# A change to a kernel

A Trainium2 kernel in raw Bass. Each change is traced through the code before it is run; then its result is given, and at the end why.

## The inputs

The reference program's inputs, by name, type and shape:

~~~text
x: float32 [32, 64, 256]
ctx_2048: float32 [32, 64, 256]
mask_BxS2_bf1: bool [32, 64]
L0_xattn_ln1_w: float32 [256]
L0_xattn_ln1_b: float32 [256]
L0_xattn_q_w: float32 [256, 256]
L0_xattn_q_b: float32 [256]
L0_xattn_k_w: float32 [256, 256]
L0_xattn_k_b: float32 [256]
L0_xattn_v_w: float32 [256, 256]
L0_xattn_v_b: float32 [256]
L0_xattn_cproj_w: float32 [256, 256]
L0_xattn_cproj_b: float32 [256]
L0_xattn_ln2_w: float32 [256]
L0_xattn_ln2_b: float32 [256]
L0_xattn_fc_w: float32 [256, 1024]
L0_xattn_fc_b: float32 [1024]
L0_xattn_proj_w: float32 [1024, 256]
L0_xattn_proj_b: float32 [256]
~~~

## The kernel

This version passes the check below. Parts that the changes do not touch are left out, as marked.

~~~python
from contextlib import ExitStack
import numpy as np
import concourse.bass as bass
from concourse import mybir
F32 = mybir.dt.float32
F32R = mybir.dt.float32r
BF16 = mybir.dt.bfloat16
U8 = mybir.dt.uint8
ALU = mybir.AluOpType
ACT = mybir.ActivationFunctionType
AX = mybir.AxisListType
P = 128
B, S, D, H = 32, 64, 256, 16
HD = D // H
INNER = 4 * D
N = B * S
KC = D // P
MB = INNER // P
GT = 256
TT = GT // P
# ... lines 21 to 37 left out
COLS = {"ln1_w": 0, "ln1_b": 2, "q_b": 4, "k_b": 6, "v_b": 8, "ln2_w": 10, "ln2_b": 12, "fc_b": 14,
        "q_b0": 14 + MB, "k_b0": 16 + MB}
N_COLS = 18 + MB
TILE = 32
QUADS = P // TILE
class Group:
    def __init__(self, j, c):
        self.j, self.c = j, c
        self.slot = c % 2
    def count(self, per_group, k=0):
        const = per_group * self.c + k
        if isinstance(self.j, int):
            return 2 * per_group * self.j + const
        return self.j * (2 * per_group) + const
    def loads(self, per_load, before=0):
        const = per_load * (self.c // 2 + 1 - before)
        if isinstance(self.j, int):
            return per_load * self.j + const
        return self.j * per_load + const
    def stacks(self, per_group, before=0):
        return per_group * ((self.c + 1) // 2 - before)
    def start(self):
        return self.count(GT)
def wait(eng, sem, value):
    if isinstance(value, int) and value <= 0:
        return
    eng.wait_ge(sem, value)
def build(nc, x, ctx_t, mask, cols, cproj_b, proj_b, q_w0, k_w0, q_w, k_w, v_w, cproj_w, fc_w, proj_w, out):
# ... lines 66 to 69 left out
    with ExitStack() as stack:
# ... lines 71 to 77 left out
        w_raw = {n: sb(f"w_raw_{n}", [P, KC, D]) for n in names}
        w_hi = {n: sb(f"w_hi_{n}", [P, KC, D], F32R) for n in names}
        w_lo = {n: sb(f"w_lo_{n}", [P, KC, D], F32R) for n in names}
        fc_raw = sb("fc_raw", [P, KC, INNER])
        fc_hi = sb("fc_hi", [P, KC, INNER], F32R)
        fc_lo = sb("fc_lo", [P, KC, INNER], F32R)
# ... lines 84 to 86 left out
        col = sb("col", [P, N_COLS])
        q_bias = sb("q_bias", [P, KC])
# ... lines 89 to 98 left out
        c_bias = sb("c_bias", [P, D])
        cb_rows = sb("cb_rows", [P, D])
# ... lines 101 to 111 left out
        ctx_in = [sb(f"ctx_in{s}", [P, KC, GT]) for s in range(2)]
        ctx_hi = sb("ctx_hi", [P, KC, GT], F32R)
        ctx_lo = sb("ctx_lo", [P, KC, GT], F32R)
# ... lines 115 to 139 left out
        hb = [sb(f"hb{s}", [P, TT, D]) for s in range(2)]
# ... lines 141 to 144 left out
        z2 = sb("z2", [P, TT, D])
        z2_hi = sb("z2_hi", [P, KC, GT], F32R)
        z2_lo = sb("z2_lo", [P, KC, GT], F32R)
        gelu = fc_raw[:].rearrange("p k (m t) -> p (k m) t", t=GT)
# ... lines 149 to 153 left out
        w_raw["q0"] = lent[:, 1536:2048].rearrange("p (k d) -> p k d", k=KC)
        w_raw["k0"] = lent[:, 2048:2560].rearrange("p (k d) -> p k d", k=KC)
        vb_rep = lent[:, 2560:2816].rearrange("p (k t) -> p k t", k=KC)
        mask0 = lent[:, 2816:3072]
        for i, n in enumerate(("q0", "k0")):
            w_hi[n] = proj_hi[:, KC * i:KC * i + KC, :]
            w_lo[n] = proj_hi[:, KC * (2 + i):KC * (2 + i) + KC, :]
        y = [sb(f"y{s}", [P, TT, D]) for s in range(2)]
        front = psum("front", [P, QUADS, 512])
        bank0 = front[:, 0, :].rearrange("p (k t) -> p k t", k=2)
        bank1 = front[:, 1, :].rearrange("p (k t) -> p k t", k=2)
        scores = front[:, 2:4, :]
        quads = [front[:, 2 - 2 * p:4 - 2 * p, :].rearrange("p a (e c) -> p (a e) c", e=2) for p in range(TT)]
        bank4 = psum("bank4", [P, 2, 256])
        bank5 = psum("bank5", [P, 2, 256])
# ... lines 169 to 175 stand in the diff
        cb_loaded = sem("cb_loaded")
        pb_loaded = sem("pb_loaded")
        mask_loaded = sem("mask_loaded")
        x_loaded = [sem(f"x_loaded{s}") for s in range(3)]
        ctx_loaded = [sem(f"ctx_loaded{s}") for s in range(2)]
        stacked = [sem(f"stacked{s}") for s in range(2)]
        n_stacked = [sem(f"n_stacked{p}") for p in range(TT)]
# ... lines 183 to 192 left out
        w_high = {n: sem(f"w_high_{n}") for n in ("q", "k", "v", "c", "fc", "proj")}
        w_split = {n: sem(f"w_split_{n}") for n in ("q", "k", "v", "c", "fc", "proj")}
        for n in ("q0", "k0"):
            w_loaded[n], w_high[n], w_split[n] = sem(f"w_loaded_{n}"), sem(f"w_high_{n}"), sem(f"w_split_{n}")
# ... lines 197 to 206 left out
        bias_summed = sem("bias_summed")
        bias_ready = sem("bias_ready")
# ... lines 209 to 227 left out
        n_kept = sem("n_kept")
# ... lines 229 to 235 left out
        hid_made = sem("hid_made")
# ... lines 237 to 245 left out
        q_left = sem("q_left")
# ... lines 247 to 253 left out
        ctx_split = sem("ctx_split")
# ... lines 255 to 261 left out
        block = stack.enter_context(nc.Block())
        def ctx_parts(a):
            return (z2_hi, z2_lo) if a.c == 1 else (ctx_hi, ctx_lo)
        def in_tiles(ap):
            return ap.rearrange("p (t w) -> p t w", t=TT)
        def k_bank(a):
            return bank4 if a.c == 1 else bank0
        def q_bank(a):
            return bank5 if a.c == 1 else bank1
        def hid_bank(g, p):
            return bank5[:, p, :] if g.c == 0 else (bank1, bank5)[p][:, 0, :]
        def late(g):
            return isinstance(g.j, int) and g.count(1) >= G - 2
        def is_last(g):
            return late(g) and g.count(1) == G - 1
        def fc_bank(g, m):
            return (bank5, bank6)[m % 2] if late(g) else (bank4, bank5)[m % 2]
        def mlp_out(g, t):
            if is_last(g) and t:
                return bank7[:, 0, :, :].rearrange("p k t -> p (k t)")
            return (bank4 if late(g) else bank6)[:, t, :]
# ... lines 283 to 291 left out
        def _(sp):
            def stack_mask(g):
                sp.dma_start(k_stack[g.slot][MASK_ROW:MASK_ROW + 1].rearrange("r h t m w -> r h (t m w)"),
                             mask_rows[g.c:g.c + 1].rearrange("r t m w -> r (t m w)").unsqueeze(1)
                             .broadcast_to([1, H // KC, KC * GT])) \
                  .then_inc(stacked[g.slot], 16)
            def stack_parts(g):
                for k in range(PARTS):
                    sp.wait_ge((k_lead, k_second, k_third)[k], g.count(1))
                    sp.wait_ge((q_lead, q_second, q_third)[k], g.count(1))
                    for n in range(SLOTS):
                        if max(K_SLOTS[n], Q_SLOTS[n]) == k:
                            k_at, q_at = K_SLOTS[n], PARTS + Q_SLOTS[n]
                            sp.dma_start(stack_kq[g.slot][n:MASK_ROW:SLOTS]
# ... lines 306 to 308 left out
                              .then_inc(stacked[g.slot], 16)
# ... lines 310 to 331 left out
            def store(c):
                sp.wait_ge(y_made, c.count(1, 1))
                sp.dma_start(out_rows[:, bass.ds(c.count(TT), TT), :], y[c.slot][:]).then_inc(stored[c.slot], 16)
# ... lines 335 to 342 left out
            def load_x(g):
                wait(sp, z_made, g.count(1, -2))
                wait(sp, xb_made, g.count(1, -2))
                sp.dma_start(x_in[g.c % 3][:], x_rows[:, bass.ds(g.count(TT), TT), :]).then_inc(x_loaded[g.c % 3], 16)
            def load_ctx(g):
                wait(sp, ctx_split, g.count(1, -1))
                sp.dma_start(ctx_in[g.slot][:],
                             ctx_v[:, :, bass.ds(g.start(), GT)]).then_inc(ctx_loaded[g.slot], 16)
            def load_w(name, dst, w):
                sp.dma_start(dst[:], w.rearrange("(k p) n -> p k n", p=P)).then_inc(w_loaded[name], 16)
            def load_row(dst, v, loaded):
                sp.dma_start(dst[:], v.rearrange("(a n) -> a n", a=1).broadcast_to([P, D])).then_inc(loaded, 16)
            load_x(Group(0, 0))
            load_w("q0", w_raw["q0"], q_w0)
            sp.dma_start(col[:], cols[:, :]).then_inc(col_loaded, 16)
            sp.dma_start(mask0_u8[:], mask.rearrange("(a t) -> a t", a=1)[:, 0:GT].broadcast_to([P, GT])) \
              .then_inc(mask0_loaded, 16)
            load_w("v", w_raw["v"], v_w)
# ... lines 361 to 369 left out
            for t in range(TT):
                sp.wait_ge(y_made, last.count(1, 1 + t))
                sp.dma_start(out_rows[:, last.count(TT, t), :], y[last.slot][:, t, :]).then_inc(stored[last.slot], 16)
# ... lines 373 to 375 left out
        def _(pool):
            gp = nc.gpsimd
            gp.memset(ident[:], 0.0).then_inc(idents_zeroed, 1)
            gp.memset(ident_b[:], 0.0).then_inc(idents_zeroed, 1)
            gp.memset(power[:], -0.5)
            gp.memset(one_rows[:], 1.0).then_inc(one_rows_set, 1)
            pool.wait_ge(idents_zeroed, 2)
            for t in (ident, ident_b):
                gp.affine_select(out=t[:], in_=t[:], compare_op=ALU.not_equal, fill=1.0, base=0,
                                 pattern=[[-1, P]], channel_multiplier=1).then_inc(idents_ready, 1)
# ... lines 386 to 393 stand in the diff
                gp.tensor_tensor(rs1[:], ve1[:], power[:], ALU.pow).then_inc(rs1_made, 1)
            def x_and_bias(a):
                pool.wait_ge(x_loaded[a.c % 3], 16 * (a.c // 3 + 1))
                pool.wait_ge(bias_ready, 2)
                wait(pool, hid_made, a.count(2, -2))
                gp.tensor_tensor(xb[a.slot][:], x_in[a.c % 3][:],
                                 c_bias[:].unsqueeze(1).broadcast_to([P, TT, D]), ALU.add).then_inc(xb_made, 1)
            def rest_of_w(name):
                pool.wait_ge(w_high[name], 1)
                gp.tensor_tensor(w_lo[name][:], w_raw[name][:], w_hi[name][:].bitcast(F32),
                                 ALU.subtract).then_inc(w_split[name], 1)
            def third_k(a):
                third(a, "k", k_second, k_third)
            def third_q(a):
                third(a, "q", q_second, q_third)
            def first_step(c, b):
                for n in n0_parts:
                    gp.memset(n[:], 0.0)
                for bd in v_bd:
                    gp.memset(bd[:], 0.0).then_inc(v_zeroed, 1)
                pool.wait_ge(idents_ready, 2)
                pool.wait_ge(v_zeroed, 2)
                for n in n0_parts:
                    gp.memset(n[:, :, 2 * 2 * KC:2 * 2 * KC + 1], 1.0).then_inc(n0_set, 1)
                scale_1(c)
                pool.wait_ge(mask0_loaded, 16)
                gp.tensor_scalar(mask0[:], mask0_u8[:], 1.0, -MASKED, ALU.subtract, ALU.mult).then_inc(mask0_made, 1)
                pool.wait_ge(mask0_made, 1)
                pool.wait_ge(tables_made, 3)
                for w in range(2):
                    gp.tensor_scalar(sel[:, 0, :, w, :], mask0[:].rearrange("p (b k) -> p b k", k=S),
                                     row_of[:, 4 * KC:4 * KC + 1], pair_of[:, w:w + 1], ALU.mult,
                                     ALU.add).then_inc(sel_made, 1)
# ... lines 427 to 440 stand in the diff
                x_and_bias(b)
                pool.wait_ge(w_high["proj"], 1)
                gp.tensor_tensor(proj_lo[:], proj_raw[:], proj_hi[:].bitcast(F32),
                                 ALU.subtract).then_inc(w_split["proj"], 1)
                third_k(a)
                third_q(a)
# ... lines 447 to 451 left out
                rest_of_ctx(Group(0, 3))
                rest_of_o(b, 1)
                row_scale(b, 0)
                row_scale(b, 1)
            def full_step(a, b, c, ahead=True):
                third_k(a)
# ... lines 458 to 464 left out
                if ahead:
                    rest_of_ctx(Group(a.j, a.c + 1))
                rest_of_o(b, 1)
                row_scale(b, 0)
                row_scale(b, 1)
# ... lines 470 to 481 left out
            def third(g, n, second, made):
                pool.wait_ge(second, g.count(1))
                wait(pool, stacked[g.slot], g.stacks(16 * LOADS, before=1))
                gp.tensor_tensor(part[n, 2][g.slot][:], rest[n][:], part[n, 1][g.slot][:],
                                 ALU.subtract).then_inc(made, 1)
            def row_scale(g, p):
                pool.wait_ge(var2_made, g.count(2, p + 1))
                gp.tensor_tensor(rs2[:, p:p + 1], ve2[:, p:p + 1], power[:, 0:1], ALU.pow).then_inc(rs2_made, 1)
            def keep_hidden(g, p):
                pool.wait_ge(hid_made, g.count(2, p + 1))
                if p == 0:
                    wait(pool, y_made, g.count(1, -1))
                pool.wait_ge(pb_loaded, 16)
                gp.tensor_tensor(hb[g.slot][:, p, :], hid[:, p, :], pb_rows[:], ALU.add).then_inc(hb_made, 1)
            def rest_of_o(g, p):
                pool.wait_ge(o_high, g.count(2, p + 1))
                wait(pool, projected, g.count(2, p))
                gp.tensor_tensor(o_lo[:], o[:], o_hi[:].bitcast(F32), ALU.subtract).then_inc(o_split, 1)
            run_steps(pool, first_step, second_step, full_step, last_attention, last_mlp)
        @block.scalar
        def _(act):
            sc = nc.scalar
            def fetch_table(func):
                sc.activation(table_scratch[:], one_rows[0:1, 0:1], func)
            def lead(g, n, made, bank, bias, first):
                act.wait_ge(made, g.count(1, 1))
                wait(act, stacked[g.slot], g.stacks(16 * LOADS, before=1))
# ... lines 509 to 512 left out
            def second(g, n, left, made):
                act.wait_ge(left, g.count(1))
                sc.copy(part[n, 1][g.slot][:], rest[n][:]).then_inc(made, 1)
            def keep_maxima(g, p):
                act.wait_ge(n_turned, g.count(2, p + 1))
                wait(act, n_stacked[p], g.count(16, -16))
                sc.copy(n_t[p][:], n_t_ps1 if g.c == 1 else n_t_ps).then_inc(n_kept, 1)
            def stack_maxima(g, p):
                act.wait_ge(n_kept, g.count(2, p + 1))
# ... lines 522 to 524 left out
            def exp(g, p):
                wait(act, weighed, g.count(2, p - 1))
                for s in range(2):
                    act.wait_ge(shifted, g.count(4, 2 * p + s + 1))
                    sc.activation(probs[p][:, 4 * s:4 * s + 4, :, :],
                                  scores[:, s, :].rearrange("p (h b q) -> p h b q", h=4, b=2),
                                  ACT.Exp, scale=SCALE).then_inc(exped, 1)
            def o_lead(g, p):
                act.wait_ge(o_made, g.count(2, p + 1))
                wait(act, projected, g.count(2, p))
                sc.copy(o_hi[:], o[:]).then_inc(o_high, 1)
# ... lines 536 to 543 left out
            def high_of_ctx(a):
                act.wait_ge(ctx_loaded[a.slot], a.loads(16))
# ... lines 546 to 548 left out
            def high_of_z2(c):
# ... lines 550 to 552 left out
                wait(act, fc_made, c.count(4))
                high(z2_hi, bank0, z2_high)
            def keep_v(a, zeroed=False):
                act.wait_ge(v_made, a.count(1, 1))
                if zeroed:
                    act.wait_ge(v_zeroed, 2)
                wait(act, weighed, a.count(2, -2))
                for b in range(2):
                    for par in range(2):
                        last = sc.copy(
                            v_bd[a.slot][S * par:S * par + S, :, :, par, :]
                            .rearrange("p (t b) h d -> p t b h d", b=2)[:, :, b, :, :],
                            bank6[S * b:S * b + S, :, :].rearrange("p t (h w d) -> p t h w d", w=2,
                                                                   d=HD)[:, :, :, par, :])
                last.then_inc(v_kept, 1)
            def high_of_z(a):
                act.wait_ge(z_turned, a.count(1, 1))
                wait(act, q_made, a.count(1))
# ... lines 571 to 575 left out
            def second_k(a):
                second(a, "k", k_left, k_second)
# ... lines 578 to 583 left out
            def scaled_high(name, dst, src, scale, chunks=range(KC)):
                for k in chunks:
                    sc.activation(dst[:, k, :], src[:, k, :], ACT.Copy,
                                  scale=col[:, COLS[scale] + k:COLS[scale] + k + 1]).then_inc(w_high[name], 1)
            def half_of_tables():
                act.wait_ge(mask0_made, 1)
                act.wait_ge(tables_made, 3)
                for w in range(2):
                    sc.activation(sel[:, 1, :, w, :], mask0.rearrange("p (b k) -> p b k", k=S), ACT.Identity,
                                  scale=row_of[:, 4 * KC:4 * KC + 1], bias=pair_of[:, 2 + w:3 + w]).then_inc(sel_made, 1)
            def keep_q(c):
                act.wait_ge(q_made, c.count(1, 1))
                act.wait_ge(bias_ready, 1)
                for m in range(KC):
                    last = sc.activation(q_f[:, m, :], bank1[:, m, :], ACT.Identity, bias=q_bias0[:, m:m + 1])
                last.then_inc(q_kept, 1)
            def keep_first_maxima(c, p):
                act.wait_ge(n_turned, c.count(2, p + 1))
                sc.copy(n0_t[p][:], n0_ps[p]).then_inc(n_kept, 1)
            def first_exp(c, p):
                wait(act, weighed, c.count(2, p - 1))
                for a in range(2):
                    act.wait_ge(shifted, c.count(4, 2 * p + a + 1))
                    sc.activation(probs[p][:].rearrange("p (m i) b q -> p i m (b q)", m=KC)[:, 2 * a:2 * a + 2, :, :],
                                  quads[p][:, 2 * a:2 * a + 2, :].rearrange("p i (m c) -> p i m c", m=KC),
                                  ACT.Exp, scale=SCALE).then_inc(exped, 1)
            def first_step(c, b):
                act.dma_start(ctx_in[0][:], ctx_v[:, :, 0:GT]).then_inc(ctx_loaded[0], 16)
                act.dma_start(w_raw["k0"], k_w0.rearrange("(k p) n -> p k n", p=P)).then_inc(w_loaded["k0"], 16)
                act.wait_ge(one_rows_set, 1)
                fetch_table(ACT.Exp)
                high_of_ctx(c)
                act.wait_ge(w_loaded["k0"], 16)
                high(w_hi["k0"], w_raw["k0"], w_high["k0"])
                act.wait_ge(w_loaded["q0"], 16)
                act.wait_ge(col_loaded, 16)
                scaled_high("q0", w_hi["q0"], w_raw["q0"], "ln1_w")
                high_of_z(c)
                act.wait_ge(w_loaded["v"], 16)
                high(w_hi["v"], w_raw["v"], w_high["v"])
                half_of_tables()
                keep_q(c)
# ... lines 626 to 654 stand in the diff
                keep_v(b, zeroed=True)
                high_of_z(a)
                act.wait_ge(bias_ready, 3)
                chunk(c, 0)
                act.wait_ge(w_loaded["proj"], 16)
                high(proj_hi, proj_raw, w_high["proj"])
                keep_maxima(b, 0)
# ... lines 662 to 668 left out
                second_k(a)
                chunk(c, 3)
                second_q(a)
                keep_v(a)
                fetch_table(ACT.Exp)
                exp(b, 0)
                exp(b, 1)
                o_lead(b, 0)
                high_of_ctx(Group(0, 3))
                o_lead(b, 1)
# ... lines 679 to 681 left out
            def full_step(a, b, c, ahead=True):
                fetch_table(ACT.Exp)
# ... lines 684 to 726 left out
        def _(dve):
            ve = nc.vector
            def rest_of_w(name):
                dve.wait_ge(w_high[name], 1)
                ve.tensor_tensor(w_lo[name][:], w_raw[name][:], w_hi[name][:].bitcast(F32),
                                 ALU.subtract).then_inc(w_split[name], 1)
            def rest_of_scaled(name, lo, raw, hi, scale, chunks=range(KC)):
                for k in chunks:
                    dve.wait_ge(w_high[name], k + 1)
                    ve.scalar_tensor_tensor(lo[:, k, :], raw[:, k, :],
                                            col[:, COLS[scale] + k:COLS[scale] + k + 1],
                                            hi[:, k, :].bitcast(F32), ALU.mult,
                                            ALU.subtract).then_inc(w_split[name], 1)
            def first_maxima(c, p):
                dve.wait_ge(scored, c.count(2, p + 1))
                dve.wait_ge(n0_set, 2)
                ve.reduce_max(mx[p][:].rearrange("p (i j) -> p i j", i=QUADS),
                              quads[p].rearrange("p i (j k) -> p i j k", k=S),
                              AX.X).then_inc(maxed, 1)
                dve.wait_ge(maxed, c.count(2, p + 1))
                lead, rest = [n0_parts[p][:, :, 0:2 * 2 * KC].rearrange("p i (j w) -> p i j w", w=2)[:, :, :, w]
                              for w in range(2)]
                m = mx[p][:].rearrange("p (i j) -> p i j", i=QUADS)
                ve.tensor_scalar(lead, m, -1.0, None, ALU.mult).then_inc(n_lead, 1)
                dve.wait_ge(n_lead, c.count(2, p + 1))
                ve.scalar_tensor_tensor(rest, m, -1.0, lead, ALU.mult, ALU.subtract).then_inc(n_split, 1)
            def carry_wait():
                ve.memset(wait_carrier[:], 0.0)
            def maxima(g, p):
# ... lines 756 to 759 left out
                wait(dve, n_turned, g.count(2, p - 1))
                lead, rest = [n_parts[p][:, :, k, :] for k in range(N_PARTS)]
                m = mx[p][:].rearrange("p (w i) -> p w i", w=2)
                ve.tensor_scalar(lead, m, -1.0, None, ALU.mult).then_inc(n_lead, 1)
                dve.wait_ge(n_lead, g.count(2, p + 1))
                ve.scalar_tensor_tensor(rest, m, -1.0, lead, ALU.mult, ALU.subtract).then_inc(n_split, 1)
            def hidden(g, p):
                dve.wait_ge(projected, g.count(2, p + 1))
                dve.wait_ge(xb_made, g.count(1, 1))
                wait(dve, hb_made, g.count(2, p - 1))
                ve.tensor_tensor(hid[:, p, :], hid_bank(g, p), xb[g.slot][:, p, :], ALU.add).then_inc(hid_made, 1)
                dve.wait_ge(hid_made, g.count(2, p + 1))
                ve.bn_stats(st2[:, p, :], hid[:, p, :]).then_inc(st2_made, 1)
            def variance2(g, p):
# ... lines 774 to 777 left out
                ve.tensor_scalar(ve2[:, p:p + 1], mv2[:, p, 1:2], EPS, None, ALU.add).then_inc(var2_made, 1)
            def normal2(g, p):
                dve.wait_ge(rs2_made, g.count(2, p + 1))
                wait(dve, z2_turned, g.count(1))
                ve.tensor_scalar(z2[:, p, :], hid[:, p, :], mv2[:, p, 0:1], rs2[:, p:p + 1],
                                 ALU.subtract, ALU.mult).then_inc(z2_made, 1)
            def left(g, n, lead, bank, bias, second, rest_made):
                dve.wait_ge(lead, g.count(1))
                wait(dve, second, g.count(1, -1))
# ... lines 787 to 790 left out
            def outputs(g, p):
                dve.wait_ge(weighed, g.count(2, p + 1))
                ve.reciprocal(recip[:], bank7[:, 1, :, :]).then_inc(recip_made, 1)
                dve.wait_ge(recip_made, g.count(2, p + 1))
                wait(dve, o_split, g.count(2, p))
                ve.tensor_tensor(o[:], bank7[:, 0, :, :], recip[:], ALU.mult).then_inc(o_made, 1)
            def output(c):
                dve.wait_ge(mlp_made, c.count(1, 1))
                dve.wait_ge(hb_made, c.count(2, 2))
                wait(dve, stored[c.slot], c.loads(16, before=1))
                bank = bank4 if late(c) else bank6
                ve.tensor_tensor(y[c.slot][:], bank[:], hb[c.slot][:], ALU.add).then_inc(y_made, 1)
            def parts_of(g, m):
                dve.wait_ge(gelued, g.count(4, m + 1))
                wait(dve, mlp_made, g.count(1))
                ve.tensor_copy(g_hi[:, 2 * m:2 * m + 2, :], gelu[:, 2 * m:2 * m + 2, :]).then_inc(g_high, 1)
                dve.wait_ge(g_high, g.count(4, m + 1))
                ve.tensor_tensor(g_lo[:, 2 * m:2 * m + 2, :], gelu[:, 2 * m:2 * m + 2, :],
                                 g_hi[:, 2 * m:2 * m + 2, :].bitcast(F32), ALU.subtract).then_inc(g_split, 1)
            def stats1(a):
                dve.wait_ge(x_loaded[a.c % 3], 16 * (a.c // 3 + 1))
                for t in range(TT):
                    last = ve.bn_stats(st1[:, t, :], x_in[a.c % 3][:, t, :])
                last.then_inc(st1_made, 1)
            def variance1(a):
                dve.wait_ge(st1_made, a.count(1, 1))
                carry_wait()
                for t in range(TT):
                    last = ve.bn_aggr(mv1[:, t, :], st1[:, t, :])
                last.then_inc(mv1_made, 1)
                dve.wait_ge(mv1_made, a.count(1, 1))
                ve.tensor_scalar(ve1[:], mv1[:, :, 1], EPS, None, ALU.add).then_inc(var1_made, 1)
            def normal1(a):
                dve.wait_ge(rs1_made, a.count(1, 1))
                wait(dve, z_turned, a.count(1))
# ... lines 826 to 829 left out
            def left_k(a):
                left(a, "k", k_lead, k_bank(a), col[:, COLS["k_b"]:COLS["k_b"] + KC], k_third, k_left)
            def left_q(a):
                left(a, "q", q_lead, q_bank(a), q_bias, q_third, q_left)
            def rest_of_z(a):
                dve.wait_ge(z_high, a.count(1, 1))
                wait(dve, q_made, a.count(1))
                ve.tensor_tensor(z_lo[:], q_bank(a)[:], z_hi[:].bitcast(F32), ALU.subtract).then_inc(z_split, 1)
            def rest_of_ctx(a):
                hi, lo = ctx_parts(a)
                dve.wait_ge(ctx_high, a.count(1, 1))
                ve.tensor_tensor(lo[:], ctx_in[a.slot][:], hi[:].bitcast(F32), ALU.subtract).then_inc(ctx_split, 1)
            def rest_of_z2(c):
                dve.wait_ge(z2_high, c.count(1, 1))
                wait(dve, fc_made, c.count(4))
                ve.tensor_tensor(z2_lo[:], bank0[:], z2_hi[:].bitcast(F32), ALU.subtract).then_inc(z2_split, 1)
            def first_step(c, b):
# ... lines 847 to 851 left out
                ve.tensor_reduce(row_of[:], ident[:].rearrange("p (i r) -> p r i", r=TILE), AX.X,
                                 ALU.add).then_inc(row_of_made, 1)
                dve.wait_ge(row_of_made, 1)
                ve.tensor_reduce(pair_of[:], row_of[:, 0:4 * KC].rearrange("p (j w) -> p j w", w=2), AX.X,
                                 ALU.add).then_inc(tables_made, 1)
                ve.tensor_reduce(even_odd[:], row_of[:].rearrange("p (w d) -> p w d", w=2), AX.X,
                                 ALU.add).then_inc(tables_made, 1)
                ve.tensor_copy(sel_ones[:], row_of[:, 4 * KC:4 * KC + 1].broadcast_to([P, S])).then_inc(tables_made, 1)
                stats1(c)
                variance1(c)
                rest_of_ctx(c)
                normal1(c)
                rest_of_w("k0")
                rest_of_scaled("q0", w_lo["q0"], w_raw["q0"], w_hi["q0"], "ln1_w")
                rest_of_z(c)
                dve.wait_ge(tables_made, 3)
                dve.wait_ge(bias_summed, 1)
                ve.tensor_tensor(q_bias0[:], bank7[:, 0, 0, 0:KC], col[:, COLS["q_b0"]:COLS["q_b0"] + KC],
                                 ALU.add).then_inc(bias_ready, 1)
                dve.wait_ge(k_made, c.count(1, 1))
                for m in range(KC):
                    for w in range(2):
                        last = ve.tensor_scalar(k_bd[:, m, :, w, :], bank0[:, m, :].rearrange("p (b k) -> p b k", k=S),
                                                col[:, COLS["k_b0"] + m:COLS["k_b0"] + m + 1], even_odd[:, w:w + 1],
                                                ALU.add, ALU.mult)
                last.then_inc(k_spread, 1)
                ve.tensor_copy(vb_rep[:], col[:, COLS["v_b"]:COLS["v_b"] + KC].unsqueeze(2)
                               .broadcast_to([P, KC, P])).then_inc(vb_repeated, 1)
# ... lines 880 to 914 stand in the diff
                ve.tensor_tensor(fc_bias[:], bank4[:, 1, 0:MB], col[:, COLS["fc_b"]:COLS["fc_b"] + MB],
                                 ALU.add).then_inc(bias_ready, 1)
                maxima(b, 0)
                parts_of(c, 0)
                rest_of_z(a)
                maxima(b, 1)
                left_k(a)
                parts_of(c, 1)
                left_q(a)
                parts_of(c, 2)
                stats1(Group(0, 3))
                variance1(Group(0, 3))
# ... lines 927 to 938 left out
            def full_step(a, b, c, ahead=True):
                normal2(c, 0)
                left_k(a)
                normal2(c, 1)
                left_q(a)
# ... lines 944 to 981 left out
            def last_mlp(c):
# ... lines 983 to 986 left out
                dve.wait_ge(stored[c.slot], c.loads(16, before=1))
                for t in range(TT):
                    dve.wait_ge(mlp_made, c.count(1, 1 + t))
                    dve.wait_ge(hb_made, c.count(2, 1 + t))
                    ve.tensor_tensor(y[c.slot][:, t, :], mlp_out(c, t), hb[c.slot][:, t, :],
                                     ALU.add).then_inc(y_made, 1)
            run_steps(dve, first_step, second_step, full_step, last_attention, last_mlp)
        @block.tensor
        def _(pe):
            mm = nc.tensor.matmul
# ... lines 997 to 1027 left out
            def turn_first_maxima(c, p):
                pe.wait_ge(n_split, c.count(2, p + 1))
                mm(n0_ps[p], n0_parts[p][:].rearrange("p i r -> p (i r)"), ident_b[:], start=True, stop=True,
                   skip_group_check=True).then_inc(n_turned, 1)
            def first_shift(c, p):
                pe.wait_ge(n_kept, c.count(2, p + 1))
                pe.wait_ge(maxed, c.count(2, p + 1))
                for e in range(2):
                    if e:
                        pe.wait_ge(half_shifted, 2 * p + 2)
                    for m in range(KC):
                        for b in range(2):
                            rows = slice(P * p + S * b, P * p + S * b + S)
                            for a in range(2):
                                quad = slice(TILE * (2 * a + e), TILE * (2 * a + e) + TILE)
                                at = quads[p][:, 2 * a + e, P * m + S * b:P * m + S * b + S]
                                mm(at, k_bd[quad, m, 2 * p + b, :, :].rearrange("p w k -> p (w k)"), q_f[quad, m, rows],
                                   start=True, stop=False, skip_group_check=True)
                                last = mm(at, sel[quad, m, 2 * p + b, :, :].rearrange("p w k -> p (w k)"),
                                          n0_t[p][quad, S * b:S * b + S], start=False, stop=True, skip_group_check=True)
                                if m == KC - 1 and b == 1:
                                    last.then_inc(shifted if e else half_shifted, 1)
# ... lines 1050 to 1054 left out
            def score(g, p):
                if p == 0:
                    wait(pe, exped, g.count(4))
# ... lines 1058 to 1068 left out
            def turn_maxima(g, p):
                pe.wait_ge(n_split, g.count(2, p + 1))
                if p:
                    pe.wait_ge(n_kept, g.count(2, 1))
# ... lines 1073 to 1078 left out
            def shift(g, p):
# ... lines 1080 to 1085 left out
                for s in range(2):
                    for i in range(4):
                        for b in range(2):
                            rows = slice(S * b, S * b + S)
                            for par in range(2):
                                h = 2 * (4 * s + i) + par
                                last = mm(scores[S * par:S * par + S, s, P * i + S * b:P * i + S * b + S],
# ... lines 1093 to 1097 left out
            def weigh(g, p):
                pe.wait_ge(exped, g.count(4, 2 * p + 2))
                wait(pe, o_made, g.count(2, p))
                for half in range(KC):
                    for b in range(2):
                        cols_b = slice(S * b, S * b + S)
                        for kind in range(2):
                            for i in range(4):
                                hp = 4 * half + i
                                w = ones_bd[:] if kind else v_bd[g.slot][:, 2 * p + b, hp, :, :]
                                last = mm(bank7[32 * i:32 * i + 32, kind, half, cols_b],
                                          w.rearrange("p w d -> p (w d)"), probs[p][:, hp, b, :],
                                          start=True, stop=True, skip_group_check=True)
                last.then_inc(weighed, 1)
            def project(g, p, g_next):
                pe.wait_ge(o_split, g.count(2, p + 1))
                if g.c == 0:
                    pe.wait_ge(q_left, 1)
                    wait(pe, hid_made, p)
                elif p == 0 and g_next is not None:
                    pe.wait_ge(q_left, g_next.count(1))
                for k in range(KC):
                    last = three_pass(hid_bank(g, p), o_hi[:, k, :], o_lo[:, k, :], w_hi["c"][:, k, :],
                                      w_lo["c"][:, k, :], k == 0, k == KC - 1)
                last.then_inc(projected, 1)
            def fc_chunk(g, m):
                bank = fc_bank(g, m)
                for h in range(2):
                    cols_m = slice(P * (2 * m + h), P * (2 * m + h) + P)
                    for k in range(KC):
                        last = three_pass(bank[:, h, :], fc_hi[:, k, cols_m], fc_lo[:, k, cols_m],
                                          z2_hi[:, k, :], z2_lo[:, k, :], h == 0 and k == 0, k == KC - 1)
                last.then_inc(fc_made, 1)
            def make_k(a):
                pe.wait_ge(ctx_split, a.count(1, 1))
                wait(pe, z2_split, a.count(1, -2))
                if a.c == 2:
                    pe.wait_ge(exped, 4)
                by_feature(k_bank(a), "k" if a.c else "k0", *ctx_parts(a)).then_inc(k_made, 1)
            def make_v(a, t):
                if t == 0:
                    if 0 < a.c < 3:
                        pe.wait_ge(v_kept, a.count(1))
                    wait(pe, y_made, a.count(1, -2))
                rows = slice(P * t, P * t + P)
                hi, lo = ctx_parts(a)
                for k in range(KC):
                    last = three_pass(bank6[:, t, :], hi[:, k, rows], lo[:, k, rows],
                                      w_hi["v"][:, k, :], w_lo["v"][:, k, :], t == 0 and k == 0, k == KC - 1)
                if t == TT - 1:
                    last.then_inc(v_made, 1)
            def turn_z(a):
                pe.wait_ge(z_made, a.count(1, 1))
                if a.c == 2:
                    pe.wait_ge(exped, 4)
                elif a.c > 2:
                    pe.wait_ge(hid_made, a.count(2, -3))
                turn(q_bank(a), z).then_inc(z_turned, 1)
# ... lines 1156 to 1161 left out
            def column_sums(out_cols, w_name_raw, vec, blocks):
                for m in blocks:
                    for k in range(KC):
                        last = mm(out_cols[:, m:m + 1], w_name_raw[:, k, P * m:P * m + P],
                                  col[:, COLS[vec] + k:COLS[vec] + k + 1],
                                  start=(m == 0 and k == 0), stop=(k == KC - 1), skip_group_check=True)
                return last
            def keep_clock(out_ap, n):
                for _ in range(n):
                    mm(out_ap, ident_b[:], ident_b[:], start=True, stop=True, skip_group_check=True)
            def first_step(c, b):
                pe.wait_ge(idents_ready, 2)
                keep_clock(scores[:, 0, 0:P], 40)
                pe.wait_ge(col_loaded, 16)
                pe.wait_ge(w_loaded["q0"], 16)
                column_sums(bank7[:, 0, 0, 0:KC], w_raw["q0"], "ln1_b", range(KC)).then_inc(bias_summed, 1)
                turn_z(c)
                keep_clock(scores[:, 0, 0:P], 4)
                pe.wait_ge(w_split["k0"], 1)
                make_k(c)
                pe.wait_ge(w_split["q0"], KC)
# ... lines 1183 to 1223 stand in the diff
            def mlp(g, m, t):
                rows = slice(P * t, P * t + P)
                for k in (2 * m, 2 * m + 1):
                    last = three_pass(mlp_out(g, t), g_hi[:, k, rows], g_lo[:, k, rows],
                                      proj_hi[:, k, :], proj_lo[:, k, :],
                                      k == 0 and (t == 0 or is_last(g)), k == MB - 1)
                return last
            def mlp_chunks(c, chunks):
                for m in chunks:
# ... lines 1233 to 1236 left out
            def second_step(a, b, c):
                pe.wait_ge(exped, 4)
                turn_z2(c)
                column_sums(bank4[:, 1, 0:MB], fc_raw, "ln2_b", range(MB // 2, MB)).then_inc(bias_summed, 1)
                pe.wait_ge(z2_split, c.count(1, 1))
                pe.wait_ge(w_split["fc"], KC)
                pe.wait_ge(bias_ready, 3)
                fc_chunk(c, 0)
                pe.wait_ge(stacks_set[0], 16)
                pe.wait_ge(stacks_set[1], 16)
                stacked_score(b)
                turn_z(a)
                pe.wait_ge(hid_made, c.count(2, 2))
                fc_chunk(c, 1)
                make_k(a)
                score(b, 1)
                turn_maxima(b, 0)
                pe.wait_ge(gelued, c.count(4, 1))
                fc_chunk(c, 2)
                make_q(a)
                turn_maxima(b, 1)
                pe.wait_ge(gelued, c.count(4, 2))
                fc_chunk(c, 3)
                make_v(a, 0)
                make_v(a, 1)
                shift(b, 0)
                pe.wait_ge(v_kept, a.count(1, 1))
                pe.wait_ge(w_split["proj"], 1)
# ... lines 1265 to 1267 left out
                weigh(b, 0)
                mlp_chunks(c, (2,))
                weigh(b, 1)
                project(b, 0, a)
# ... lines 1272 to 1274 left out
                project(b, 1, a)
                turn_maxima(a, 0)
                score(a, 1)
                turn_z(Group(0, 3))
            def full_step(a, b, c, ahead=True):
# ... lines 1280 to 1291 left out
                pe.wait_ge(hid_made, c.count(2, 2))
# ... lines 1293 to 1377 left out
~~~

## The check

Each version is built for the chip and then run in the instruction-level simulator with its race detector on. The run must end, and the outputs must be finite and agree with the reference within bounds. A version can fail by a data race, a semaphore race, a deadlock, NaN or inf, wrong values, a read of memory that it has not written, or a refusal by the build. The simulator fills memory that was never written with NaN and refuses most reads of bytes that still belong to an earlier tile. The race detector takes semaphore waits and drains, with what follows from them, as order. Queue order serves between TensorE's matmuls and transposes, except in the row-tile case below; on another engine it does not order a compute instruction's write after an earlier compute instruction's read, whatever the distance. It also counts as data races, when nothing orders them, two engines on one PSUM bank and 32-partition quadrant, reads included; two matmuls from different row tiles of one tiling mode into one bank and quadrant; and two Pool instructions in which different Q7 cores both read or both write the same 16 partitions, the cores being counted from each operand's start partition. A wait on an engine's compute instruction covers its earlier compute instructions. Most reads of SBUF or PSUM bytes last written under another tensor's name are refused, padding included.

## Change 1, to the kernel above

~~~diff
--- before.py
+++ after.py
@@ -169,7 +169,7 @@
         bank6 = psum("bank6", [P, 2, 256])
         bank7 = psum("bank7", [P, 2, KC, P])
         n_t_ps = bank4[0:N_PARTS * H // KC, 0, 0:KC * P]
-        n0_ps = [bank5[:, 0, 0:P], bank4[:, 0, 0:P]]
+        n0_ps = [bank5[:, 0, P * p:P * p + P] for p in range(TT)]
         n_t_ps1 = bank7[0:N_PARTS * H // KC, 1, :, :].rearrange("p k t -> p (k t)")
         w_loaded = {n: sem(f"w_loaded_{n}") for n in ("q", "k", "v", "c", "fc", "proj")}
         col_loaded = sem("col_loaded")
@@ -386,8 +386,15 @@
             def rest_of_ctx(a):
                 pool.wait_ge(ctx_loaded[a.slot], a.loads(16))
                 pool.wait_ge(ctx_high, a.count(1, 1))
-                gp.tensor_tensor(ctx_lo[:], ctx_in[a.slot][:], ctx_hi[:].bitcast(F32),
-                                 ALU.subtract).then_inc(ctx_split, 1)
+                hi, lo = ctx_parts(a)
+                gp.tensor_tensor(lo[:], ctx_in[a.slot][:], hi[:].bitcast(F32), ALU.subtract).then_inc(ctx_split, 1)
+            def rest_of_scaled(name, lo, raw, hi, scale, chunks):
+                for k in chunks:
+                    pool.wait_ge(w_high[name], k + 1)
+                    gp.scalar_tensor_tensor(lo[:, k, :], raw[:, k, :],
+                                            col[:, COLS[scale] + k:COLS[scale] + k + 1],
+                                            hi[:, k, :].bitcast(F32), ALU.mult,
+                                            ALU.subtract).then_inc(w_split[name], 1)
             def scale_1(a):
                 pool.wait_ge(var1_made, a.count(1, 1))
                 wait(pool, z_made, a.count(1))
@@ -427,14 +434,18 @@
                 rest_of_w("v")
                 scale_1(b)
                 rest_of_w("k")
+                rest_of_scaled("q", w_lo["q"], w_raw["q"], w_hi["q"], "ln1_w", (0, 1))
+                rest_of_ctx(b)
+                rest_of_scaled("fc", fc_lo, fc_raw, fc_hi, "ln2_w", (0,))
+                rest_of_w("c")
                 x_and_bias(c)
-                rest_of_w("c")
                 rest_of_o(c, 0)
-                third_k(b)
+                rest_of_scaled("fc", fc_lo, fc_raw, fc_hi, "ln2_w", (1,))
                 rest_of_o(c, 1)
                 row_scale(c, 0)
+                third_k(b)
+                row_scale(c, 1)
                 third_q(b)
-                row_scale(c, 1)
                 scale_1(Group(0, 2))
             def second_step(a, b, c):
                 rest_of_ctx(a)
@@ -626,29 +637,29 @@
                 act.wait_ge(w_loaded["k"], 16)
                 high(w_hi["k"], w_raw["k"], w_high["k"])
                 high_of_ctx(b)
+                act.wait_ge(w_loaded["q"], 16)
+                scaled_high("q", w_hi["q"], w_raw["q"], "ln1_w")
+                keep_first_maxima(c, 0)
                 act.wait_ge(w_loaded["fc"], 16)
                 scaled_high("fc", fc_hi, fc_raw, "ln2_w", (0,))
-                keep_first_maxima(c, 0)
-                keep_v(c, zeroed=True)
-                act.wait_ge(w_loaded["q"], 16)
-                scaled_high("q", w_hi["q"], w_raw["q"], "ln1_w")
                 keep_first_maxima(c, 1)
                 first_exp(c, 0)
+                keep_v(c, zeroed=True)
                 act.wait_ge(w_loaded["c"], 16)
                 high(w_hi["c"], w_raw["c"], w_high["c"])
+                first_exp(c, 1)
                 high_of_z(b)
-                first_exp(c, 1)
+                o_lead(c, 0)
                 lead_k(b)
-                o_lead(c, 0)
+                scaled_high("fc", fc_hi, fc_raw, "ln2_w", (1,))
                 act.wait_ge(bias_ready, 2)
                 lead_q(b)
-                scaled_high("fc", fc_hi, fc_raw, "ln2_w", (1,))
-                second_k(b)
+                o_lead(c, 1)
                 for s in range(2):
                     set_stack(s)
-                o_lead(c, 1)
+                second_k(b)
+                fetch_table(ACT.Gelu_apprx_tanh)
                 second_q(b)
-                fetch_table(ACT.Gelu_apprx_tanh)
             def second_step(a, b, c):
                 high_of_z2(c)
                 high_of_ctx(a)
@@ -880,35 +891,30 @@
                 stats1(b)
                 variance1(b)
                 first_maxima(c, 0)
+                first_maxima(c, 1)
                 normal1(b)
-                rest_of_scaled("q", w_lo["q"], w_raw["q"], w_hi["q"], "ln1_w")
-                first_maxima(c, 1)
-                rest_of_ctx(b)
-                dve.wait_ge(bias_summed, 2)
-                ve.tensor_tensor(q_bias[:], bank7[:, 1, 0, 0:KC], col[:, COLS["q_b"]:COLS["q_b"] + KC], ALU.add)
-                dve.wait_ge(cb_loaded, 16)
-                ve.tensor_tensor(c_bias[:], bank7[:, 0, :, :].rearrange("p k t -> p (k t)"), cb_rows[:],
-                                 ALU.add).then_inc(bias_ready, 1)
-                rest_of_scaled("fc", fc_lo, fc_raw, fc_hi, "ln2_w", (0,))
                 dve.wait_ge(mask_loaded, 16)
                 ve.tensor_scalar(mask_rows[:], mask_u8[:].rearrange("g (t w) -> g t w", t=TT).unsqueeze(2)
                                  .broadcast_to([G, TT, KC, P]), 1.0, -MASKED, ALU.subtract,
                                  ALU.mult).then_inc(mask_ready, 1)
                 outputs(c, 0)
+                dve.wait_ge(bias_summed, 2)
+                ve.tensor_tensor(q_bias[:], bank4[:, 0, 0:KC], col[:, COLS["q_b"]:COLS["q_b"] + KC], ALU.add)
+                dve.wait_ge(cb_loaded, 16)
+                ve.tensor_tensor(c_bias[:], bank4[:, 1, :], cb_rows[:], ALU.add).then_inc(bias_ready, 1)
                 rest_of_z(b)
-                left_k(b)
                 outputs(c, 1)
-                left_q(b)
                 hidden(c, 0)
                 variance2(c, 0)
+                left_k(b)
                 hidden(c, 1)
                 variance2(c, 1)
+                left_q(b)
                 stats1(Group(0, 2))
                 variance1(Group(0, 2))
             def second_step(a, b, c):
                 normal2(c, 0)
                 normal2(c, 1)
-                rest_of_scaled("fc", fc_lo, fc_raw, fc_hi, "ln2_w", (1,))
                 rest_of_z2(c)
                 normal1(a)
                 dve.wait_ge(bias_summed, 3)
@@ -1183,41 +1189,40 @@
                 make_q(c)
                 pe.wait_ge(w_split["v"], 1)
                 make_v(c, 0)
-                make_v(c, 1)
                 first_score(c, 0)
                 first_score(c, 1)
+                make_v(c, 1)
+                turn_first_maxima(c, 0)
+                first_shift(c, 0)
+                turn_first_maxima(c, 1)
                 pe.wait_ge(w_loaded["q"], 16)
+                column_sums(bank4[:, 0, 0:KC], w_raw["q"], "ln1_b", range(KC))
                 pe.wait_ge(w_loaded["c"], 16)
                 pe.wait_ge(vb_repeated, 1)
-                pe.wait_ge(bias_ready, 1)
-                column_sums(bank7[:, 1, 0, 0:KC], w_raw["q"], "ln1_b", range(KC))
                 for k in range(KC):
-                    last = mm(bank7[:, 0, :, :].rearrange("p k t -> p (k t)"), vb_rep[:, k, :], w_raw["c"][:, k, :],
+                    last = mm(bank4[:, 1, :], vb_rep[:, k, :], w_raw["c"][:, k, :],
                               start=(k == 0), stop=(k == KC - 1), skip_group_check=True)
                 last.then_inc(bias_summed, 1)
-                turn_first_maxima(c, 0)
-                first_shift(c, 0)
-                turn_z(b)
-                turn_first_maxima(c, 1)
                 pe.wait_ge(v_kept, 1)
                 pe.wait_ge(ones_ready, 2)
-                pe.wait_ge(bias_ready, 2)
+                pe.wait_ge(bias_ready, 1)
                 weigh(c, 0)
                 first_shift(c, 1)
+                turn_z(b)
                 pe.wait_ge(w_split["k"], 1)
-                pe.wait_ge(n_kept, 2)
+                weigh(c, 1)
+                pe.wait_ge(bias_ready, 2)
                 make_k(b)
-                weigh(c, 1)
+                pe.wait_ge(w_split["c"], 1)
+                project(c, 0, b)
                 pe.wait_ge(w_split["q"], KC)
                 make_q(b)
-                pe.wait_ge(w_split["c"], 1)
-                project(c, 0, b)
                 make_v(b, 0)
                 make_v(b, 1)
+                project(c, 1, b)
                 pe.wait_ge(w_loaded["fc"], 16)
                 pe.wait_ge(k_left, 1)
                 column_sums(bank4[:, 1, 0:MB], fc_raw, "ln2_b", range(MB // 2))
-                project(c, 1, b)
             def stacked_score(g):
                 pe.wait_ge(stacked[g.slot], g.stacks(16 * LOADS))
                 score(g, 0)
~~~

### Trace

1. The diff, hunk by hunk.
 - `n0_ps`: both transposed-maxima tiles now lie in bank5, columns 0:128 and 128:256. The second was in bank4.
 - Pool helpers: `rest_of_ctx` uses `ctx_parts` (z2_hi/z2_lo for group 1); a Pool `rest_of_scaled` is new (`w_split`, `w_high`).
 - Pool `first_step`: takes q's low part, ctx of b and both fc low parts; `third_k`, `row_scale` and `rest_of_w("c")` move.
 - ACT `first_step`: reorders `scaled_high`, `keep_first_maxima`, `keep_v`, `o_lead`, `second_k` and the table fetch.
 - DVE `first_step`: drops the q, fc and ctx work, reads the bias sums from bank4, and puts `hidden(c, 0)` before `left_k(b)` and `hidden(c, 1)` before `left_q(b)`. `second_step` drops fc part 1.
 - PE `first_step`: `make_v(c, 1)`, the maxima turns, the sums (now bank4), `turn_z(b)` and `weigh` move; `project(c, 0, b)` now precedes `make_q(b)`.

2. bank5 for both `n0_ps`. Could PE's second turn meet ACT's read of the first? PE runs `turn_first_maxima(c, 0)`, `first_shift(c, 0)`, then `turn_first_maxima(c, 1)`. `first_shift` has `pe.wait_ge(n_kept, c.count(2, p + 1))`, which is n_kept >= 1 for p = 0, so ACT's copy is finished. Each turn is a single start/stop matmul, so clearing the bank's bits loses no sum. The next bank5 writer is `turn_z(b)`, after `first_shift(c, 1)` with n_kept >= 2. This use is ordered.

3. The sums in bank4. `column_sums` writes [:, 0, 0:2], then the vb_rep matmuls write [:, 1, :]. The second `start` clears the bank's bits only after the first sum is complete, and the Trainium skill's PSUM page says that only bits are cleared, not data. DVE reads after `bias_summed` >= 2 and its `c_bias` raises `bias_ready` to 2; `make_k(b)`, the next bank4 writer, follows `pe.wait_ge(bias_ready, 2)`. bank7 is reused by `weigh(c, 0)` after `bias_ready` >= 1, the read of the q0 sum. Both banks are covered.

4. `ctx_split` now gets increments from DVE (c) and Pool (b). Can Pool's increment meet `make_k(c)`'s wait for 1? ACT reaches `high_of_ctx(b)` after `keep_q(c)`, which waits for q_made >= 1. `make_q(c)` follows `make_k(c)`, which waited for ctx_split >= 1. Pool waits for ctx_high >= 2. Pool's increment therefore comes after that wait, and it raises the count to 2.

5. Pool's scaled low parts. The operands are SBUF, start at partition 0 and have matching [128, n] shapes, with a [P, 1] col scalar. `w_high` follows ACT's waits on the weight and, earlier, on `col_loaded`. Both fc increments come from Pool; PE waits for KC = 2 in `second_step`. `gelu` overlays fc_raw, so its writer must follow Pool's reads: `fc_chunk(c, 0)` comes after w_split fc >= 2, though the wait inside `chunk` is in left-out lines. Whether Pool takes `scalar_tensor_tensor` at build time, the Trainium skill does not say.

6. `make_v(c, 0)` and `make_v(c, 1)` with scores between them. The bank6 group opens with `start` at t = 0, k = 0, and t = 1 finds its columns' bits clear. `first_score`'s body is left out; the readers of its result take `quads`, which lie in front banks 0 to 3. No printed line puts a bank6 write between the halves. `v_made` rises at t = 1, before ACT's `keep_v(c)`.

7. The moved `project(c, 0, b)`. Its lines are outside every hunk: `pe.wait_ge(o_split, g.count(2, p + 1))`, then `if g.c == 0:` and `pe.wait_ge(q_left, 1)`. Is c of `first_step` group 0? `make_k` picks "k0" exactly for a.c == 0, and `first_step` waits on `w_split["k0"]` before `make_k(c)`. So c = Group(0, 0), b = Group(0, 1), and PE needs q_left >= 1.

8. Who raises q_left to 1? It is passed as `rest_made` in DVE's `left_q(a)`, whose increment is in left-out lines 787 to 790. `first_step` prints one such call, `left_q(b)`. The numbering agrees: `left` waits for `lead` >= g.count(1), which for b is 1, and `project` for later groups waits for `q_left >= g_next.count(1)`, which is 2 for group 2. Group 0 takes `keep_q` on ACT and has no `left_q`. So the first increment belongs to group 1.

9. What does `left_q(b)` need? `dve.wait_ge(lead, g.count(1))` is q_lead >= 1. `lead_q(b)` on ACT is `lead` with `act.wait_ge(made, g.count(1, 1))`, and for q that is q_made >= 2. `make_q(c)` gives 1 and `make_q(b)` gives 2. In the old PE order `make_q(b)` stood before `project(c, 0, b)`. The new order is `project(c, 0, b)`, `pe.wait_ge(w_split["q"], KC)`, `make_q(b)`.

10. Running it: PE finishes `make_k(b)`, passes `w_split["c"]`, and stops in `project` at q_left = 0. `make_q(b)` is behind it on the same queue, so q_made stays at 1. ACT's `lead_q(b)` stays blocked, so q_lead stays at 0, and `left_q(b)` cannot run. PE's wait is on its own later instruction, through ACT and DVE.

11. Does any other queue break the circle? DVE closes a second one: its order is `hidden(c, 0)`, `variance2`, `left_k(b)`, `hidden(c, 1)`, `variance2`, `left_q(b)`. `hidden(c, 0)` waits for projected >= 1, which comes from the very `project` that PE is held in. DVE therefore cannot reach `left_q(b)` even if q_lead were high. Reordering by timing cannot help, because each queue issues in program order.

12. Can the earlier queues even reach that point? DVE's `outputs(c, 0)` needs weighed >= 1, `outputs(c, 1)` needs weighed >= 2, and `weigh(c, 1)` precedes the stopped `project`. ACT's `o_lead(c, 0)` comes before `lead_k(b)`, and Pool's `rest_of_o(c, 0)` supplies o_split. The o_split wait is met, so the stop is at q_left.

13. Weighing. Steps 2 to 6 show no fault in printed lines; Pool's legality in step 5 is a small doubt that would show at the build. The circle of steps 7 to 11 is met on every schedule: `project(c, 0, b)` waits for a count that only work after `make_q(b)` and after `hidden` can raise. The forecast is a hang in `first_step`.

Verdict before the run: it deadlocks (chance of passing: 3 in 100).

### Result

The version was refused by the build.

~~~text
ValueError: I-251: Engine Pool is invalid for TensorScalarPtr instruction. Must be DVE. A scalar_tensor_tensor runs only on the Vector engine (DVE), and the compiler refuses the program. Use nc.vector.scalar_tensor_tensor
  line 511, in _: run_steps(pool, first_step, second_step, full_step, last_attention, last_mlp)
  line 284, in run_steps: first_step(Group(0, 0), Group(0, 1))
  line 437, in first_step: rest_of_scaled("q", w_lo["q"], w_raw["q"], w_hi["q"], "ln1_w", (0, 1))
  line 394, in rest_of_scaled: gp.scalar_tensor_tensor(lo[:, k, :], raw[:, k, :],
~~~

## Trying a fix

The build refuses `gp.scalar_tensor_tensor` at line 394, reached from the q call at line 437: the instruction runs only on the Vector engine. The change set this off by adding a Pool `rest_of_scaled`; its two fc calls carry the same slip. A repair that keeps the instruction needs an engine that accepts it. The DVE helper still stands, so the three calls return there; two Pool instructions would need scratch for the unrounded product. Behind the refusal stand the circles of steps 7 to 11: `project(c, 0, b)` waits for q_left >= 1, while `make_q(b)` stands behind it and DVE's `hidden(c, 0)` stands before `left_q(b)`. Both use bank5, so `make_q(b)` must precede that project, and both `left` calls must precede `hidden(c, 0)`.

~~~diff
--- before.py
+++ after.py
@@ -389,11 +389,4 @@
                 hi, lo = ctx_parts(a)
                 gp.tensor_tensor(lo[:], ctx_in[a.slot][:], hi[:].bitcast(F32), ALU.subtract).then_inc(ctx_split, 1)
-            def rest_of_scaled(name, lo, raw, hi, scale, chunks):
-                for k in chunks:
-                    pool.wait_ge(w_high[name], k + 1)
-                    gp.scalar_tensor_tensor(lo[:, k, :], raw[:, k, :],
-                                            col[:, COLS[scale] + k:COLS[scale] + k + 1],
-                                            hi[:, k, :].bitcast(F32), ALU.mult,
-                                            ALU.subtract).then_inc(w_split[name], 1)
             def scale_1(a):
                 pool.wait_ge(var1_made, a.count(1, 1))
@@ -435,11 +428,8 @@
                 scale_1(b)
                 rest_of_w("k")
-                rest_of_scaled("q", w_lo["q"], w_raw["q"], w_hi["q"], "ln1_w", (0, 1))
                 rest_of_ctx(b)
-                rest_of_scaled("fc", fc_lo, fc_raw, fc_hi, "ln2_w", (0,))
                 rest_of_w("c")
                 x_and_bias(c)
                 rest_of_o(c, 0)
-                rest_of_scaled("fc", fc_lo, fc_raw, fc_hi, "ln2_w", (1,))
                 rest_of_o(c, 1)
                 row_scale(c, 0)
@@ -894,4 +884,6 @@
                 first_maxima(c, 1)
                 normal1(b)
+                rest_of_scaled("q", w_lo["q"], w_raw["q"], w_hi["q"], "ln1_w")
+                rest_of_scaled("fc", fc_lo, fc_raw, fc_hi, "ln2_w", (0,))
                 dve.wait_ge(mask_loaded, 16)
                 ve.tensor_scalar(mask_rows[:], mask_u8[:].rearrange("g (t w) -> g t w", t=TT).unsqueeze(2)
@@ -905,10 +897,10 @@
                 rest_of_z(b)
                 outputs(c, 1)
+                left_k(b)
+                left_q(b)
                 hidden(c, 0)
                 variance2(c, 0)
-                left_k(b)
                 hidden(c, 1)
                 variance2(c, 1)
-                left_q(b)
                 stats1(Group(0, 2))
                 variance1(Group(0, 2))
@@ -916,4 +908,5 @@
                 normal2(c, 0)
                 normal2(c, 1)
+                rest_of_scaled("fc", fc_lo, fc_raw, fc_hi, "ln2_w", (1,))
                 rest_of_z2(c)
                 normal1(a)
@@ -1214,8 +1207,8 @@
                 pe.wait_ge(bias_ready, 2)
                 make_k(b)
+                pe.wait_ge(w_split["q"], KC)
+                make_q(b)
                 pe.wait_ge(w_split["c"], 1)
                 project(c, 0, b)
-                pe.wait_ge(w_split["q"], KC)
-                make_q(b)
                 make_v(b, 0)
                 make_v(b, 1)
~~~

No Pool `scalar_tensor_tensor` remains, and `w_split` keeps its counts of KC for q and fc. `make_q(b)` now lets ACT reach `lead_q(b)`, DVE reaches `left_q(b)` without a projection, and q_left = 1 releases PE. ACT's `o_lead(c, 1)` then gets projected >= 1. The remaining risk is in the change's other moves, chiefly left-out waits that protect `lent` or bank4, and in data races that the refusal hid. The printed chains show no further circle. Chance of passing: 77 in 100.

The patched version passed the check.

The passing check confirms the cure of the refusal; the hang was never run, no hunk was tested alone, and the patched version was not run on a chip. "both `left` calls must precede `hidden(c, 0)`" is false: only `left_q(b)` must, since `project(c, 0, b)` waits for no `k_left`. "Both use bank5, so" misplaces the need, which the `q_left` wait makes. Given up are Pool's scaled splits, the early projection, `hidden(c, 1)` ahead of `left_q(b)`, and `hidden(c, 0)` ahead of the `left` calls, of which the move past `left_k(b)` was not needed.

## Why change 1 failed

The rule comes from the message: a `scalar_tensor_tensor` needs the Vector engine, whatever its operands and waits are. Before the change every printed call of it stood on `ve`, and Pool's splits, such as `rest_of_w`, used `gp.tensor_tensor`.

The second fault, read from the code and not run, has its own rule: a queue may not wait for a count that only work behind that wait can bring about. PE's old order kept to it, with `make_q(b)` ahead of the projection, and so did DVE's, with `left_q(b)` ahead of `hidden(c, 0)`.

On a chip. The build refuses this version, so no program exists and nothing reaches a chip.

The trace in hindsight. Step 5 checked shapes, partitions and waits of Pool's scaled split, then left open whether Pool takes the instruction at all. Step 13 made that "a small doubt" and ranked a run-time hang above it, though a build refusal is met before any run. Its statement that steps 2 to 6 show no fault in printed lines is false, since the refused call is printed in the diff, and its forecast of a hang named the wrong outcome. The printed code held a hint: every `scalar_tensor_tensor` printed before the change is on `ve`, and the Pool block prints only other calls. That was ground for more weight, not proof.

Steps 7 to 11 describe a second fault that the printed lines support. No run showed this hang, because the refusal came first. The patched version lacks both circles: it puts `make_q(b)` back before `project(c, 0, b)` on PE and `left_q(b)` before `hidden(c, 0)` on DVE.

To carry over. When a change moves a `scalar_tensor_tensor` from the Vector queue to Pool, check that the instruction may run on the new engine before tracing waits; the message here states that it runs only on DVE. A refusal at build outranks any hang, since it is met first.
